# A change to a kernel

A Trainium2 kernel in raw Bass. Each change is traced through the code before it is run; then its result is given, and at the end why.

## The inputs

From the reference program:

~~~python
kernel_name = 'mk_seq_postln_d1_jaxref_r4_5dff55'
~~~

The reference program's inputs, by name, type and shape:

~~~text
L0_attn_x: float32 [4, 1024, 256]
L0_attn_in_proj_w: float32 [768, 256]
L0_attn_in_proj_b: float32 [768]
L0_attn_out_proj_w: float32 [256, 256]
L0_attn_out_proj_b: float32 [256]
L0_ffn_router_weight: float32 [16, 256]
L0_ffn_e_bias: float32 [16]
L0_ffn_gate_w: float32 [16, 128, 256]
L0_ffn_up_w: float32 [16, 128, 256]
L0_ffn_down_w: float32 [16, 256, 128]
L0_ffn_sh_gate_w: float32 [256, 256]
L0_ffn_sh_up_w: float32 [256, 256]
L0_ffn_sh_down_w: float32 [256, 256]
~~~

## The kernel

This version passes the check below. Parts that the changes do not touch are left out, as marked.

~~~python
import concourse.bass as bass
from concourse import mybir
from contextlib import ExitStack
F32 = mybir.dt.float32
F16 = mybir.dt.float16
ALU = mybir.AluOpType
ACT = mybir.ActivationFunctionType
AX = mybir.AxisListType
P = 128
B, S, D = 4, 1024, 256
T = B * S
H, HD = 16, 16
WIN = 64
NE, I, NSH, TOPK = 16, 128, 2, 4
NX = NE + NSH
EPS = 1e-5
CH = 512
NC = T // CH
NT = CH // P
KD = D // P
NH2 = S // CH
WSC = 64.0
BIG = 32768.0
NCB, NHB = 4, 3
HG = 4
# ... lines 26 to 32 stand in the diff
def max_units():
    units = []
    for t in range(S // P):
# ... lines 36 to 43 stand in the diff
NEEDS = [0, next(u for u, (t, _, _, hi, _) in enumerate(UNITS) if t * P >= CH or hi > CH)]
SECOND = next(u for u, (t, *_) in enumerate(UNITS) if t * P >= CH)
TAIL = 4
FIXED = 256
def share(slot):
# ... lines 49 to 54 stand in the diff
    if not (isinstance(value, int) and value <= 0):
        eng.wait_ge(sem, value)
def rounds(eng, n, body):
    body(0, 0, 0)
    body(1, 1, 0)
    with eng.Fori(1, n // 2 - 1) as i:
        body(i * 2, 0, i)
        body(i * 2 + 1, 1, i)
    body(n - 2, 0, n // 2 - 1)
    body(n - 1, 1, n // 2 - 1, last=True)
def attention_moe(nc, x, xT, winT, bqkT, bvr, woutT, bout, rwT, ebias, gwT, uwT, dwT, sgT, suT, sdT, out):
    with ExitStack() as ctx:
        q_dram = nc.dram_tensor("q_dram", [2, B * D // 2, NH2, 2, CH], F16).ap()
        k_dram = nc.dram_tensor("k_dram", [2, B * D // 2, NH2, 2, CH], F16).ap()
        c_dram = nc.dram_tensor("c_dram", [NE, T], F32).ap()
        banks = [ctx.enter_context(nc.psum_tensor(f"bank{i}", [P, CH], F32)) for i in range(8)]
# ... lines 71 to 73 left out
            def sb(name, shape, dt):
                return where.enter_context(nc.sbuf_tensor(prefix + name, shape, dt))
# ... lines 76 to 79 left out
        o_all = keep("o_all", [P, NH2, NR, NT, HG * HD], F32)
        wh, wl = ({"g": keep("g" + part, [P, KD, NX, I], F16), "u": keep("u" + part, [P, KD, NX, I], F16),
                   "d": keep("d" + part, [P, NX, D], F16)} for part in "hl")
        norms = norm_memory(keep)
        with ExitStack() as st:
            att = attention_memory(opener(st, "a_"))
        exps = expert_memory(keep)
        program(nc, ctx, banks, ident, proj, att, norms, exps, o_all, wh, wl, q_dram, k_dram, c_dram, x, xT, winT,
                bqkT, bvr, woutT, bout, rwT, ebias, gwT, uwT, dwT, sgT, suT, sdT, out)
def projection_memory(sb):
    stage = sb("stage", [P, KD, 3 * D], F32)
    winh = sb("winh", [P, KD, 3 * D], F16)
    winl = sb("winl", [P, KD, 3 * D], F16)
    bqk = sb("bqk", [P, 4], F32)
    bqs = sb("bqs", [P, 4], F32)
    bv = sb("bv", [P, NG, HG * HD], F32)
    xf = [sb(f"xf{p}", [P, KD, CH], F32) for p in range(2)]
    xh = [sb(f"xh{p}", [P, KD, CH], F16) for p in range(2)]
    xl = [sb(f"xl{p}", [P, KD, CH], F16) for p in range(2)]
    qkf = [sb(f"qkf{m}", [P, CH], F32) for m in range(4)]
    qk16 = [sb(f"qk16{p}", [P, 2, 4, CH], F16) for p in range(2)]
    return xf, xh, xl, qkf, qk16, stage, winh, winl, bqk, bqs, bv
def norm_memory(sb):
    wo = sb("wo", [P, KD, D], F32)
    woh = sb("woh", [P, KD, D], F16)
    wol = sb("wol", [P, KD, D], F16)
    rwf = sb("rwf", [P, KD, NE], F32)
    rwh = sb("rwh", [P, KD, NE], F16)
    rwl = sb("rwl", [P, KD, NE], F16)
# ... lines 109 to 111 left out
    Oh = sb("Oh", [P, KD, CH], F16)
    Ol = sb("Ol", [P, KD, CH], F16)
# ... lines 114 to 119 left out
    th = sb("th", [P, NT, NE], F32)
    sc = sb("sc", [P, NT, NE], F32)
    vm = sb("vm", [P, NT, NE], F32)
    pr = [sb(f"pr{i}", [P, NT, 4], F32) for i in range(2)]
    rk = sb("rk", [P, NT, 4], F32)
    gt = sb("gt", [P, NT, NE, NE], F16)
    eq = sb("eq", [P, NT, NE, NE], F16)
    lower = sb("lower", [P, NE, NE], F16)
    rank = sb("rank", [P, NT, NE], F32)
    tot = sb("tot", [P, NT], F32)
    cw = sb("cw", [P, NT, NE], F32)
    cT = sb("cT", [NE, CH], F32)
    return (wo, woh, wol, rwf, rwh, rwl, bo, eb, On, Oh, Ol, xb, x1c, z1, st, mv, ve, rstd, mhalf,
# ... lines 133 to 150 stand in the diff
    cb = [sb(f"cb{i}", [P, CH], F32) for i in range(NCB)]
    sg = [sb(f"sg{i}", [P, CH], F32) for i in range(2)]
    hf = [sb(f"hf{i}", [P, CH], F32) for i in range(2)]
    hh = [sb(f"hh{i}", [P, CH], F16) for i in range(NHB)]
    hl = [sb(f"hl{i}", [P, CH], F16) for i in range(NHB)]
    z2 = sb("z2", [P, NT, D], F32)
    oo = sb("oo", [P, NT, D], F32)
    return x1h, x1l, cb, sg, hf, hh, hl, z2, oo
def program(nc, ctx, banks, ident, proj, att, norms, exps, o_all, wh, wl, q_dram, k_dram, c_dram, x, xT, winT,
            bqkT, bvr, woutT, bout, rwT, ebias, gwT, uwT, dwT, sgT, suT, sdT, out):
# ... lines 161 to 167 stand in the diff
    zz = [z1, z2]
    pre = sems("""w_loaded0 w_loaded1 b_loaded w_hi w_lo bias_done ident_zero ident_done ones_done x_loaded0
# ... lines 170 to 176 stand in the diff
        stats_done var_done eps_done rstd_done x1_done x1t_ready x1_hi x1_lo x1_kept lg_ready th_done route_step
        c_done cT_ready cT_done cT_written g_ready u_ready silu_done sc_done h_done hi_done lo_done down_done
        z2_done stats2_done var2_done eps2_done rstd2_done out_ready out_written""", "e_")
    c_loaded = list(sems(" ".join(f"c_loaded{i}" for i in range(NCB)), "e_").values())
    stacked = [[s[f"stacked{half}{p}"] for p in range(2)] for half in range(NH2)]
    negmax = [[s[f"negmax{half}{p}"] for p in range(2)] for half in range(NH2)]
    raw_loaded = [s["raw_loaded0"], s["raw_loaded1"]]
    NM = 6
    pbank = [banks[3 + m % 2] for m in range(4)] + banks[5:7]
    FIRST_S = [[range(*((NU - TAIL) * (n * NM + m + d) // (2 * NM) for d in range(2))) for m in range(NM)]
               for n in range(2)]
# ... lines 188 to 193 stand in the diff
    FIRST = 1 + max(i for i, (qc, kt, _) in enumerate(SLOTS) if qc == 0 or kt < CH // P)
    MAXT, OTT = [FIRST, 1], [HALF[0] + 3, 2]
    gbank, ubank, ybank = banks[0:2], banks[2:4], banks[4:6]
    def nbank(c):
        return banks[0:2] if isinstance(c, int) and c == 0 else banks[6:8]
    LAG = 2
    def kept(c):
        return o_all[:].rearrange("p h (b g) j n -> p (h b) g j n", g=NG)[:, bass.ds(c, 1)].squeeze(1)
    def tiles(a):
        return a[:].rearrange("p j (g n) -> p g j n", g=NG)
    STEPS0 = {2: ["on"], 3: ["ont"], 4: ["y"], 5: ["var"], 6: ["norm"], 7: ["x1t"], 8: ["logits"], 9: ["route0"],
              10: ["route1"], 11: ["route2", "route3"], 12: ["route4"]}
    STEPS = {1: "on", 2: "ont", 3: "y", 4: "var", 6: "norm", 7: "x1t", 8: "logits", 9: "route0", 10: "route1",
# ... lines 207 to 215 left out
    with nc.Block() as block:
        @block.sync
        def _(sp):
# ... lines 219 to 223 left out
                sp.dma_start(stage[:, k, :], winT.rearrange("(k p) n -> p k n", p=P)[:, k])\
                  .then_inc(pre[f"w_loaded{k}"], 16)
            sp.dma_start(bqk[:], bqkT).then_inc(pre["b_loaded"], 16)
            sp.dma_start(bv[:].rearrange("p g n -> p (g n)"), bvr.partition_broadcast(P))\
              .then_inc(pre["b_loaded"], 16)
            load_x(1, 1)
            def project(c, p, k, last=False):
                sp.wait_ge(pre["qk_lo"], c * 4 + 4)
                settle(sp, s["settled"])
                for part in range(2):
                    for m in range(4):
                        dst = (q_dram, k_dram)[m // 2][part, bass.ds(k * (D // 2) + (m % 2) * HD * HG, HD * HG), p]
# ... lines 236 to 245 stand in the diff
                        sp.dma_start(to[at:at + HD], a[0]).then_inc(stacked[half][p], 16)
            def load_raw(n, p):
                wait(sp, s["w_lo"], (n - 1) * 3)
                g, u, d = parts(raw[p])
                if isinstance(n, int) and n < NSH:
                    gs, us = (a.rearrange("(k p) (e i) -> k p e i", p=P, i=I)[:, :, n, :] for a in (sgT, suT))
                    src = sdT.rearrange("(e i) n -> e i n", i=I)[n]
                else:
                    gs, us = (a[:, bass.ds(n - NSH, 1), :].squeeze(1).rearrange("(k p) i -> k p i", p=P)
                              for a in (gwT, uwT))
                    src = dwT[:, bass.ds(n - NSH, 1), :].squeeze(1)
                for kk in range(KD):
                    sp.dma_start(g[:, kk, :], gs[kk]).then_inc(raw_loaded[p], 16)
                    sp.dma_start(u[:, kk, :], us[kk]).then_inc(raw_loaded[p], 16)
# ... lines 260 to 267 stand in the diff
            sp.dma_start(rwf[:], rwT.rearrange("(k p) n -> p k n", p=P)).then_inc(f["w_loaded"], 16)
            sp.dma_start(bo[:], bout.partition_broadcast(P)).then_inc(f["w_loaded"], 16)
# ... lines 270 to 276 stand in the diff
                project(i * 2 + 1, 1, i)
            stack(0, 0, 1)
            for n in range(NSH):
                load_raw(n, n)
            project(NC - 2, 0, NC // 2 - 1)
            put_max(0, 0, 0)
            project(NC - 1, 1, NC // 2 - 1, last=True)
            for p in range(2):
                sp.wait_ge(qk_written[p], 128 * (NC // 2))
            stack(1, 1, 0)
            stack(1, 1, 1)
            def body(G, p, k, last=False):
# ... lines 289 to 291 left out
                if more:
                    sp.wait_ge(s["st_ready"], G * NST + FIRST * HG)
# ... lines 294 to 296 left out
                if more:
                    sp.wait_ge(s["st_ready"], G * NST + NST)
                    stack(G + 2, p, 1)
            rounds(sp, NR, body)
            def load_xb(c):
                wait(sp, f["z_done"], c * 2)
# ... lines 303 to 307 left out
            def load_c(t, e):
# ... lines 309 to 311 left out
                wait(sp, f["sc_done"], t * NE + e - NCB + 1)
                sp.dma_start(cb[e % NCB][:], c_dram[e, bass.ds(t * CH, CH)].partition_broadcast(P))\
                  .then_inc(c_loaded[e % NCB], 16)
            def chunk(t, first=False, last=False):
                for e in range(NE):
                    load_c(t, e)
                    if e == 8 and not first:
# ... lines 319 to 328 left out
            sp.wait_ge(s["pv_done"], NR * NSL)
            sp.wait_ge(s["o_done"], NR * NH2)
            sp.wait_ge(s["w_lo"], NX * 3)
            chunk(0, first=True)
            with sp.Fori(1, NC - 2) as t:
                chunk(t)
            chunk(NC - 2)
            chunk(NC - 1, last=True)
            sp.wait_ge(f["out_ready"], NC * NT)
            sp.dma_start(out[(NC - 1) * CH:, :].rearrange("(j p) n -> p j n", p=P), oo[:])\
              .then_inc(f["out_written"], 16)
            sp.wait_ge(f["out_written"], 16 * NC)
        @block.gpsimd
# ... lines 342 to 359 stand in the diff
                pool.tensor_tensor(xl[p][:], xf[p][:], xh[p][:], op=ALU.subtract).then_inc(pre["x_split"], 1)
            def project(c, p, k, last=False):
                if not last:
                    split_x(c + 1, 1 - p)
                for m in range(4):
                    pool.wait_ge(pre["qk_hi"], c * 4 + m + 1)
                    pool.tensor_tensor(qk16[p][:, 1, m, :], qkf[m][:], qk16[p][:, 0, m, :], op=ALU.subtract)\
                        .then_inc(pre["qk_lo"], 1)
            split_x(0, 0)
            rounds(pool, NC, project)
            pool.memset(mhalf[:], -0.5).then_inc(f["consts"], 1)
            pool.memset(lower[:], 1.0).then_inc(f["consts"], 1)
            pool.wait_ge(f["consts"], 2)
            pool.affine_select(out=lower[:], in_=lower[:], compare_op=ALU.is_gt, fill=0.0, base=0,
                               pattern=[[1, NE], [-1, NE]], channel_multiplier=0).then_inc(f["consts"], 1)
            pool.wait_ge(pre["ones_done"], 1)
            def copy_v(G, p):
                wait(pool, s["pv_done"], (G - 1) * NSL)
                settle(pool, s["settled"])
                pool.tensor_copy(VG[p][:], v_all[:, bass.ds(G, 1), :, :].squeeze(1)).then_inc(s["v_copied"], 1)
# ... lines 380 to 389 stand in the diff
            def add_bo(c):
                pool.wait_ge(f["xb_loaded"], c * 16 + 16)
                for j in range(NT):
                    last_ = pool.tensor_tensor(xb[:, j, :], xb[:, j, :], bo[:], op=ALU.add)
                last_.then_inc(f["xb_done"], 1)
            def rstd_(w, c, var, eps, done):
                pool.wait_ge(var, c * NT + NT)
                settle(pool, s["settled"])
                pool.tensor_scalar(ve[w][:], mv[w][:, :, 1], EPS, None, op0=ALU.add).then_inc(eps, 1)
                pool.wait_ge(eps, c + 1)
                pool.tensor_tensor(rstd[w][:], ve[w][:], mhalf[:], op=ALU.pow).then_inc(done, 1)
            def first_norm(c):
# ... lines 402 to 418 left out
            first_norm(1)
            with pool.Fori(2, NC) as c:
                add_bo(c)
                second_norm(c - 2)
                first_norm(c)
            second_norm(NC - 2)
            second_norm(NC - 1)
        @block.tensor
        def _(pe):
            def scores(G, p, k, u):
                t, piece, lo, hi, heads = UNITS[u]
                bank = sbank[u % 3]
# ... lines 431 to 455 stand in the diff
                    pe.wait_ge(s["v_copied"], G + 1)
                if kt == 0:
                    wait(pe, s["ot_done"], G * NH2 + qc)
                if i in MASKED:
# ... lines 460 to 468 stand in the diff
                pe.wait_ge(s["both_max"], G * NH2 + half + 1)
                if half:
                    pe.wait_ge(s["mT_done"], G * NH2 + 1)
                else:
                    wait(pe, s["o_done"], NH2 * G - 1)
                pe.transpose(aux[0:HG * NT, 0:P], mx[:, 0, half].rearrange("p h t -> p (h t)"), ident[:])\
                  .then_inc(s["mT_ready"], 1)
            def outT(G, qc):
                pe.wait_ge(s["ot_done"], G * NH2 + qc + 1)
                if qc and not (isinstance(G, int) and G == NR - 1):
                    pe.wait_ge(s["mT_done"], (G + 1) * NH2 + NH2)
                else:
                    wait(pe, s["o_done"], G * NH2 + qc)
                for j in range(NT):
                    mm = pe.transpose(aux[:, j * P:j * P + P], OTs[:, j * P:j * P + P], ident[:])
                mm.then_inc(s["ott_ready"], 1)
            def project(c, p, k, last=False):
                pe.wait_ge(pre["x_split"], c + 1)
                for m in range(NM):
                    bank = pbank[m]
                    if m < 4:
                        wait(pe, pre["qk_f32"], c * 4 + m - 1)
                    else:
                        wait(pe, pre["v_done"], c * NT - NT + 2 * (m - 3))
                    for half in range(1 if m < 4 else 2):
                        n = 0
                        for w, xx in ((winh, xh[p]), (winh, xl[p]), (winl, xh[p])):
                            if w is winl and isinstance(c, int) and c == 0:
                                pe.wait_ge(pre["w_lo"], KD)
                            for kk in range(KD):
                                if m < 4:
                                    mm = pe.matmul(bank[:], w[:, kk, m * P:m * P + P], xx[:, kk, :],
                                                   start=(n == 0), stop=(n == 5))
                                else:
                                    lo = (2 * (m - 4) + half) * P
                                    mm = pe.matmul(bank[:, half * D:half * D + D], xx[:, kk, lo:lo + P],
                                                   w[:, kk, 2 * D:3 * D], start=(n == 0), stop=(n == 5))
                                n += 1
                    mm.then_inc(pre["proj_ready"], 1)
                    for u in first_scores(c, m):
                        scores(0, 0, 0, u)
                    if last and m == 1:
# ... lines 511 to 517 stand in the diff
            pe.wait_ge(s["otb_zero"], 1)
            def step(c, what):
                if what == "ont":
                    pe.wait_ge(f["on_copied"], c + 1)
                    if isinstance(c, int) and c == 0:
                        pe.wait_ge(s["max_done"], NR * NU)
                    for k in range(KD):
                        wait(pe, f["x1_lo"], c * KD)
                        wait(pe, f["cT_done"], c)
                        for j in range(NT):
                            mm = pe.transpose(nbank(c)[k][:, j * P:j * P + P], On[:, j, k * P:k * P + P], ident[:])
                        mm.then_inc(f["ont_ready"], 1)
                elif what == "y":
                    pe.wait_ge(f["ont_done"], c * KD + KD)
                    for j in range(NT):
                        i = 0
                        for a, w in ((Oh, woh), (Ol, woh), (Oh, wol)):
                            for k in range(KD):
                                mm = pe.matmul(nbank(c)[j // 2][:, (j % 2) * D:(j % 2) * D + D],
                                               a[:, k, j * P:j * P + P], w[:, k, :], start=(i == 0), stop=(i == 5))
                                i += 1
                    mm.then_inc(f["y_ready"], 1)
                elif what == "x1t":
                    pe.wait_ge(f["x1_done"], c * NT + NT)
                    for k in range(KD):
                        for j in range(NT):
                            mm = pe.transpose(nbank(c)[k][:, j * P:j * P + P], x1c[:, j, k * P:k * P + P], ident[:])
                        mm.then_inc(f["x1t_ready"], 1)
                elif what == "logits":
                    pe.wait_ge(f["x1_lo"], c * KD + KD)
                    for j in range(NT):
                        i = 0
                        for a, w in ((x1h, rwh), (x1l, rwh), (x1h, rwl)):
                            for k in range(KD):
                                mm = pe.matmul(nbank(c)[0][:, j * NE:j * NE + NE],
# ... lines 553 to 555 left out
                    mm.then_inc(f["lg_ready"], 1)
                elif what == "cT":
                    pe.wait_ge(f["c_done"], c + 1)
                    for j in range(NT):
                        mm = pe.transpose(nbank(c)[0][0:NE, j * P:j * P + P], cw[:, j, :], ident[:])
                    mm.then_inc(f["cT_ready"], 1)
            pe.wait_ge(f["w_loaded"], 64)
            pe.wait_ge(f["rw_lo"], 2)
            def body(G, p, k, last=False):
                def some_scores(units):
                    for u, ahead in units:
                        if not ahead:
                            scores(G, p, k, u)
                        elif not last:
# ... lines 570 to 578 stand in the diff
                    if i == MAXT[1]:
                        maxT(G, 1)
                    if i == OTT[1] and not (isinstance(G, int) and G == 0):
                        outT(G - 1, 1)
                    if i == OTT[0]:
                        outT(G, 0)
                    if i == MAXT[0] and not last:
                        maxT(G + 1, 0)
                    if last:
                        for what in STEPS0.get(i, ()):
                            step(0, what)
                weighted(G, p, NSL - 1)
            rounds(pe, NR, body)
            outT(NR - 1, 1)
            def up(t, n):
                N = t * NX + n
                for bank, w, free, ready in ((gbank[n % 2], "g", "silu_done", "g_ready"),
                                             (ubank[n % 2], "u", "h_done", "u_ready")):
                    wait(pe, f[free], N - 1)
                    i = 0
                    for ww, xx in ((wh[w], x1h), (wh[w], x1l), (wl[w], x1h)):
                        for k in range(KD):
                            mm = pe.matmul(bank[:], ww[:, k, n, :], xx[:, k, bass.ds(t * CH, CH)],
                                           start=(i == 0), stop=(i == 5))
                            i += 1
                    mm.then_inc(f[ready], 1)
            def down(t, n):
                pe.wait_ge(f["lo_done"], t * NX + n + 1)
                if n == 0:
                    wait(pe, f["z2_done"], t * NT)
                for j in range(NT):
                    y = ybank[j // 2][:, (j % 2) * D:(j % 2) * D + D]
                    for i, (a, w) in enumerate(((hh, wh["d"]), (hh, wl["d"]), (hl, wh["d"]))):
                        mm = pe.matmul(y, a[n % NHB][:, j * P:j * P + P], w[:, n, :],
                                       start=(n == 0 and i == 0 and j % 2 == 0),
                                       stop=(n == NX - 1 and i == 2), skip_group_check=True)
                mm.then_inc(f["down_done"], 1)
            step(0, "cT")
            pe.wait_ge(f["cT_done"], 1)
            pe.wait_ge(s["exp_done"], NR * NST)
            pe.wait_ge(s["max_done"], NR * NU)
            pe.wait_ge(s["o_done"], NR * NH2)
            pe.wait_ge(s["w_lo"], NX * 3)
            def chunk(t, first=False, last=False):
                for n in range(NX):
# ... lines 624 to 626 left out
                    elif not first:
# ... lines 628 to 630 left out
            chunk(0, first=True)
# ... lines 632 to 637 left out
        def _(act):
# ... lines 639 to 641 left out
                   .then_inc(x_loaded[p], 16)
            def hi_x(c, p, k):
                act.wait_ge(x_loaded[p], k * 16 + 16)
                wait(act, pre["proj_ready"], (c - 1) * NM)
                act.copy(xh[p][:], xf[p][:]).then_inc(pre["x_hi"], 1)
            hi_x(0, 0, 0)
            for k in range(KD):
                act.wait_ge(pre[f"w_loaded{k}"], 16)
                act.mul(winh[:, k, :], stage[:, k, :], WSC).then_inc(pre["w_hi"], 1)
            act.wait_ge(pre["b_loaded"], 32)
            act.mul(bqs[:, 0:2], bqk[:, 0:2], HD ** -0.5).then_inc(pre["bias_done"], 1)
            act.copy(bqs[:, 2:4], bqk[:, 2:4]).then_inc(pre["bias_done"], 1)
            act.wait_ge(pre["bias_done"], 2)
# ... lines 655 to 661 stand in the diff
                    load_x(c + 2, p)
                if not last:
                    hi_x(c + 1, 1 - p, k + p)
                for m in range(4):
                    act.wait_ge(pre["proj_ready"], c * NM + m + 1)
                    wait(act, pre["qk_lo"], c * 4 - 4 + m + 1)
                    scale = (HD ** -0.5 if m < 2 else 1.0) / WSC
                    act.activation(qkf[m][:], pbank[m][:], ACT.Identity, bias=bqs[:, m:m + 1], scale=scale)\
                       .then_inc(pre["qk_f32"], 1)
                    if last and m == 1:
                        mT_copy(0, 0, 0, 0)
            rounds(act, NC, project)
            def split_hi(n, p, k):
# ... lines 675 to 688 stand in the diff
                wait(act, s["ott_ready"], G * NH2 + qc)
                act.copy(OTs[:], otbank[:]).then_inc(s["ot_done"], 1)
            act.wait_ge(f["w_loaded"], 64)
            act.mul(rwh[:], rwf[:], WSC).then_inc(f["rw_hi"], 1)
            act.mul(woh[:], wo[:], WSC).then_inc(f["rw_hi"], 1)
            def step(c, what):
                if what == "on":
                    wait(act, f["ont_ready"], c * KD)
                    for j in range(NT):
                        mm = act.copy(On[:, j, :].rearrange("p (g n) -> p g n", g=NG), kept(c)[:, :, j, :])
                    mm.then_inc(f["on_copied"], 1)
                elif what == "ont":
                    for k in range(KD):
                        act.wait_ge(f["ont_ready"], c * KD + k + 1)
                        wait(act, f["y_ready"], c)
                        act.copy(Oh[:, k, :], nbank(c)[k][:]).then_inc(f["ont_hi"], 1)
                elif what == "x1t":
                    if isinstance(c, int) and c == 0:
                        act.wait_ge(s["v_copied"], NR)
                    for k in range(KD):
                        act.wait_ge(f["x1t_ready"], c * KD + k + 1)
                        act.copy(x1h[:, k, bass.ds(c * CH, CH)], nbank(c)[k][:]).then_inc(f["x1_hi"], 1)
                elif what == "logits":
                    act.wait_ge(f["lg_ready"], c + 1)
                    wait(act, f["c_done"], c)
                    act.activation(th[:].rearrange("p j e -> p (j e)"), nbank(c)[0][:, 0:NT * NE], ACT.Tanh,
                                   scale=0.5 / WSC).then_inc(f["th_done"], 1)
                elif what == "cT":
                    act.wait_ge(f["cT_ready"], c + 1)
                    wait(act, f["cT_written"], c * 16)
# ... lines 719 to 726 stand in the diff
                        out_copy(G, 0)
                    if i == 1 and isinstance(G, int) and G == 0:
                        act.wait_ge(pre["qk_lo"], NC * 4)
                        act.wait_ge(pre["proj_ready"], NC * NM)
                        for q in range(2):
                            act.wait_ge(qk_written[q], 128 * (NC // 2))
                        for n in range(NSH):
                            split_hi(n, n, 0)
                    if i == HALF[0]:
                        split_hi(G + NSH, p, k + 1)
                    if i == MAXT[1]:
                        mT_copy(G, p, k, 1)
                    if i == MAXT[0] and not last:
                        mT_copy(G + 1, 1 - p, k + p, 0)
                    if last:
                        for what in STEPS0.get(i, ()):
                            step(0, what)
            rounds(act, NR, body)
            out_copy(NR - 1, NH2 - 1)
            def silu(t, n):
                N = t * NX + n
                act.wait_ge(f["g_ready"], N + 1)
                wait(act, f["h_done"], N - 1)
                act.activation(sg[n % 2][:], gbank[n % 2][:], ACT.Silu, scale=1.0 / WSC).then_inc(f["silu_done"], 1)
            def high(t, n):
                N = t * NX + n
                act.wait_ge(f["h_done"], N + 1)
                wait(act, f["down_done"], N - NHB + 1)
                act.copy(hh[n % NHB][:], hf[n % 2][:]).then_inc(f["hi_done"], 1)
            step(0, "cT")
            def chunk(t, last=False):
                for n in range(NX):
                    silu(t, n)
                    high(t, n)
                    if n in STEPS and not last:
                        step(t + 1, STEPS[n])
            chunk(0)
            with act.Fori(1, NC - 1) as t:
                chunk(t)
# ... lines 766 to 781 stand in the diff
                dve.wait_ge(s["s_ready"], G * NU + u + 1)
                if u in (0, SECOND):
                    wait(dve, s["mT_ready"], G * NH2 - 1 + (u == SECOND))
                dve.tensor_reduce(mx[:, piece, t // NT, heads[0]:heads[0] + n, t % NT],
                                  sbank[u % 3][:, 0:n * w].rearrange("p (h k) -> p h k", h=n),
                                  AX.X, ALU.max).then_inc(s["max_done"], 1)
            def both(G, half):
                dve.wait_ge(s["max_done"], G * NU + (NU if half else SECOND))
                a, b = (mx[:, n, half, :, 0 if half else NT - 1:NT] for n in range(2))
                dve.tensor_tensor(a, a, b, op=ALU.max).then_inc(s["both_max"], 1)
            def normal(G, qc):
                n = G * NH2 + qc
                dve.wait_ge(s["ott_ready"], n + 1)
                o = aux[:].rearrange("p (j h e) -> p j h e", j=NT, e=32)
                dve.reciprocal(rec[:].unsqueeze(3), o[:, :, :, HD:HD + 1]).then_inc(s["rec_done"], 1)
                dve.wait_ge(s["rec_done"], n + 1)
                dst = o_all[:, qc, bass.ds(G, 1), :, :].squeeze(1)
                for j in range(NT):
                    mm = dve.tensor_tensor(dst[:, j, :].rearrange("p (h d) -> p h d", d=HD), o[:, j, :, 0:HD],
                                           rec[:, j, :].unsqueeze(2).to_broadcast([P, HG, HD]), op=ALU.mult)
                mm.then_inc(s["o_done"], 1)
            def split_lo(n, p):
                for i, (src, hi_, dst) in enumerate(zip(parts(raw[p]), split_of(wh, n), split_of(wl, n))):
                    dve.wait_ge(s["w_hi"], 3 * n + i + 1)
                    dve.scalar_tensor_tensor(dst, src, WSC, hi_, op0=ALU.mult, op1=ALU.subtract)\
                       .then_inc(s["w_lo"], 1)
            def project(c, p, k, last=False):
                if last:
                    both(0, 0)
                for m in range(NM):
                    if m < 4:
                        dve.wait_ge(pre["qk_f32"], c * 4 + m + 1)
                        if m == 0:
                            wait(dve, qk_written[p], k * 128)
                        dve.tensor_copy(qk16[p][:, 0, m, :], qkf[m][:]).then_inc(pre["qk_hi"], 1)
                    else:
                        dve.wait_ge(pre["proj_ready"], c * NM + m + 1)
                        for n in range(2):
                            tile = p * NT + 2 * (m - 4) + n
                            dve.scalar_tensor_tensor(v_all[:, bass.ds(k * NG, NG), tile, 0:HG * HD],
# ... lines 822 to 828 left out
            dve.memset(otbank[:], 0.0).then_inc(s["otb_zero"], 1)
            for n, (lo, w, hi) in enumerate(((rwl, rwf, rwh), (wol, wo, woh))):
                dve.wait_ge(f["rw_hi"], n + 1)
                dve.scalar_tensor_tensor(lo[:], w[:], WSC, hi[:], op0=ALU.mult, op1=ALU.subtract)\
# ... lines 833 to 842 left out
            def norm(w, dst, ready):
                for j in range(NT):
                    dve.tensor_scalar(dst[:, j, :], zz[w][:, j, :], mv[w][:, j, 0:1], rstd[w][:, j:j + 1],
                                      op0=ALU.subtract, op1=ALU.mult).then_inc(ready, 1)
            def step(c, what):
# ... lines 848 to 862 left out
                elif what == "norm":
                    dve.wait_ge(f["rstd_done"], c + 1)
                    wait(dve, f["x1_kept"], c)
# ... lines 866 to 874 left out
            def route(c, part):
                done = [FROM[part]]
# ... lines 877 to 882 left out
                if part == 0:
# ... lines 884 to 890 left out
                elif part == 1:
# ... lines 892 to 894 left out
                elif part == 2:
# ... lines 896 to 908 left out
                elif part == 3:
# ... lines 910 to 913 left out
                else:
# ... lines 915 to 924 left out
                    wait(dve, f["cT_ready"], c)
                    dve.tensor_scalar(cw[:], vm[:], 2.5, None, op0=ALU.mult).then_inc(f["c_done"], 1)
                assert done[0] == (FROM + [0])[part + 1], done
            def body(G, p, k, last=False):
                for i in range(NSL):
                    for u, ahead in share(i):
# ... lines 931 to 947 left out
                    if last:
                        for what in STEPS0.get(i, ()):
                            step(0, what)
            rounds(dve, NR, body)
            normal(NR - 1, NH2 - 1)
            def gated(t, n):
# ... lines 954 to 962 left out
                wait(dve, f["lo_done"], N - 1)
                wait(dve, f["hi_done"], N - 1)
                dve.scalar_tensor_tensor(hf[n % 2][:], ubank[n % 2][:], 1.0 / WSC, sg[n % 2][:],
                                         op0=ALU.mult, op1=ALU.mult).then_inc(f["h_done"], 1)
            def low(t, n):
                N = t * NX + n
                dve.wait_ge(f["hi_done"], N + 1)
                wait(dve, f["down_done"], N - NHB + 1)
# ... lines 971 to 980 left out
            def finish(t, n):
# ... lines 982 to 985 left out
                elif n == LAG + 3:
                    dve.wait_ge(f["rstd2_done"], t + 1)
                    wait(dve, f["out_written"], t * 16)
                    norm(1, oo, f["out_ready"])
            def chunk(t, first=False, last=False):
                for n in range(NX):
                    if not first:
# ... lines 993 to 997 left out
            chunk(0, first=True)
# ... lines 999 to 1003 left out
def halves_first(a):
    return a.reshape(B, NH2, CH, D).swapaxes(0, 1).reshape(T, D)
def kernel(**inputs):
# ... lines 1007 to 1011 left out
    def by_dim(a):
        return a.reshape(NG, HG, HD, *a.shape[1:]).swapaxes(1, 2).reshape(a.shape)
    def by_pair(a):
        return a.reshape(NG, 2, 2, HD, *a.shape[1:]).swapaxes(2, 3).reshape(a.shape)
# ... lines 1016 to 1042 left out
    return r.results[0]["out"].reshape(NH2, B, CH, D).swapaxes(0, 1).reshape(B, S, D)
~~~

## The check

Each version is built for the chip and then run in the instruction-level simulator with its race detector on. The run must end, and the outputs must be finite and agree with the reference within bounds. A version can fail by a data race, a semaphore race, a deadlock, NaN or inf, wrong values, a read of memory that it has not written, or a refusal by the build. The simulator fills memory that was never written with NaN and refuses most reads of bytes that still belong to an earlier tile. The race detector takes semaphore waits and drains, with what follows from them, as order. Queue order serves between TensorE's matmuls and transposes, except in the row-tile case below; on another engine it does not order a compute instruction's write after an earlier compute instruction's read, whatever the distance. It also counts as data races, when nothing orders them, two engines on one PSUM bank and 32-partition quadrant, reads included; two matmuls from different row tiles of one tiling mode into one bank and quadrant; and two Pool instructions in which different Q7 cores both read or both write the same 16 partitions, the cores being counted from each operand's start partition. A wait on an engine's compute instruction covers its earlier compute instructions. Most reads of SBUF or PSUM bytes last written under another tensor's name are refused, padding included.

## Change 1, to the kernel above

~~~diff
--- before.py
+++ after.py
@@ -26,7 +26,7 @@
 NG = H // HG
 NR = B * NG
 VW = HG * (HD + 1)
-MR = 112
+KR = 3 * HD
 SLOTS = [(qc, kt, max(qc * CH, kt * P - WIN)) for qc in range(NH2) for kt in range(S // P)
          if kt * P - WIN < (qc + 1) * CH]
 NSL = len(SLOTS)
@@ -36,8 +36,9 @@
         w = min(P * t + P + WIN, S)
         for piece, (lo, hi) in enumerate([(0, min(w, CH)), (CH, w)]):
             if hi > lo:
-                n = {1: 1, 2: 2, 3: 2}.get(CH // (hi - lo), HG)
-                units += [(t, piece, lo, hi, range(h, h + n)) for h in range(0, HG, n)]
+                firsts = (2, 0) if CH // (hi - lo) > 1 else (2, 0, 3, 1)
+                n = HG // len(firsts)
+                units += [(t, piece, lo, hi, range(h, h + n)) for h in firsts]
     return units
 UNITS = max_units()
 NU = len(UNITS)
@@ -49,6 +50,13 @@
     cols = [(qc + 1) * CH - q0 + FIXED for qc, _, q0 in SLOTS]
     lo, hi = (NU * sum(cols[:n]) // sum(cols) for n in (slot, slot + 1))
     return [((n - TAIL) % NU, n >= TAIL) for n in range(lo, hi)]
+def heads_of(slot):
+    units = share(slot)
+    first = UNITS[units[0][0]][4][0] if units else HG // 2
+    return (0, 2, 1, 3) if first >= HG // 2 else (2, 0, 3, 1)
+HEADS = [heads_of(i) for i in range(NSL)]
+def lane(h):
+    return 64 * (h // 2)
 def settle(eng, sem):
     eng.sem_inc(sem, 1)
 def wait(eng, sem, value):
@@ -133,18 +141,19 @@
             th, sc, vm, pr, rk, gt, eq, lower, rank, tot, cw, cT)
 def attention_memory(sb):
     v_all = sb("v_all", [P, NR, S // P, VW], F32)
-    QS = [sb(f"QS{p}", [P, NH2, HG, CH], F16) for p in range(2)]
+    QS = [sb(f"QS{p}", [P, NH2, HG // 2, CH], F16) for p in range(2)]
     KS = [sb(f"KS{p}", [P, NH2, HG // 2, CH], F16) for p in range(2)]
     VG = [sb(f"VG{p}", [P, S // P, VW], F32) for p in range(2)]
-    idb = sb("idb", [P, P], F16)
-    tri = sb("tri", [P, P], F16)
+    idb = sb("idb", [P, 2, P], F16)
+    tri = sb("tri", [P, 2, P], F16)
+    late = sb("late", [P, 2, P], F16)
     mx = sb("mx", [P, 2, NH2, HG, NT], F32)
     mT = [sb(f"mT{half}", [HG * NT, P], F16) for half in range(NH2)]
     OTs = sb("OTs", [P, CH], F32)
     rec = sb("rec", [P, NT, HG], F32)
     raw = [sb(f"raw{p}", [P, 2 * KD * I + D], F32) for p in range(2)]
     PT = [sb(f"PT{p}", [P, HG, CH], F32) for p in range(2)]
-    return v_all, QS, KS, VG, idb, tri, mx, mT, OTs, rec, raw, PT
+    return v_all, QS, KS, VG, idb, tri, late, mx, mT, OTs, rec, raw, PT
 def expert_memory(sb):
     x1h = sb("x1h", [P, KD, T], F16)
     x1l = sb("x1l", [P, KD, T], F16)
@@ -161,7 +170,7 @@
     def sems(names, prefix):
         return {n: ctx.enter_context(nc.semaphore(prefix + n)) for n in names.split()}
     xf, xh, xl, qkf, qk16, stage, winh, winl, bqk, bqs, bv = proj
-    v_all, QS, KS, VG, idb, tri, mx, mT, OTs, rec, raw, PT = att
+    v_all, QS, KS, VG, idb, tri, late, mx, mT, OTs, rec, raw, PT = att
     (wo, woh, wol, rwf, rwh, rwl, bo, eb, On, Oh, Ol, xb, x1c, z1, st, mv, ve, rstd, mhalf,
      th, sc, vm, pr, rk, gt, eq, lower, rank, tot, cw, cT) = norms
     x1h, x1l, cb, sg, hf, hh, hl, z2, oo = exps
@@ -170,7 +179,7 @@
         x_loaded1 x_hi x_split proj_ready qk_f32 qk_hi qk_lo v_done qk_written0 qk_written1""", "p_")
     x_loaded = [pre["x_loaded0"], pre["x_loaded1"]]
     qk_written = [pre["qk_written0"], pre["qk_written1"]]
-    s = sems("""zeroed stack_zero tri_done stack_const otb_zero stacked00 stacked01 stacked10 stacked11
+    s = sems("""zeroed tri_done stack_const otb_zero stacked00 stacked01 stacked10 stacked11
         negmax00 negmax01 negmax10 negmax11 v_copied s_ready masked max_done both_max mT_ready
         mT_done st_ready exp_done pv_done ot_done ott_ready rec_done o_done raw_loaded0 raw_loaded1 w_hi w_lo settled""", "a_")
     f = sems("""w_loaded consts rw_hi rw_lo on_copied ont_ready ont_hi ont_done xb_loaded xb_done y_ready z_done
@@ -188,6 +197,7 @@
     sbank, stbank, otbank, aux = banks[0:3], banks[3:6], banks[6], banks[7]
     NRAW = 2 * KD + 1
     NST = NSL * HG
+    LAST_MAX = [max(u for u in range(NU) if u % 3 == n) for n in range(3)]
     LAST_OF = [max(u for u in range(NST) if u % 3 == n) for n in range(3)]
     HALF = [max(i for i, sl in enumerate(SLOTS) if sl[0] == qc) for qc in range(NH2)]
     MASKED = [i for i, (_, kt, q0) in enumerate(SLOTS) if kt * P + WIN > q0]
@@ -236,10 +246,9 @@
                         sp.dma_start(dst, qk16[p][:, part, m, :]).then_inc(qk_written[p], 16)
             def stack(G, p, half):
                 for e in range(2):
-                    for dst, src, n, both_at, one_at in ((QS[p], q_dram, HG // 2, 0, 2 * HD),
-                                                         (KS[p], k_dram, 0, HD, 0)):
+                    for dst, src, both_at, one_at in ((QS[p], q_dram, 0, 2 * HD), (KS[p], k_dram, HD, 0)):
                         a = src[:, bass.ds(G * (2 * HD) + e * HD, HD), half].rearrange("s d i t -> s d (i t)")
-                        to = dst[:, half, n * e:n * e + 2, :].rearrange("p i t -> p (i t)")
+                        to = dst[:, half].rearrange("p i t -> p (i t)")
                         at = 64 * e + both_at
                         sp.dma_start(to[at:at + 2 * HD], a).then_inc(stacked[half][p], 16)
                         at = 64 * e + one_at
@@ -260,8 +269,10 @@
                 sp.dma_start(d, src).then_inc(raw_loaded[p], 16)
             def put_max(G, p, half):
                 sp.wait_ge(s["mT_done"], G * NH2 + half + 1)
-                sp.dma_start(QS[p][MR:MR + 1, half, :, :].rearrange("o h t -> o (h t)"), mT[half][:])\
-                  .then_inc(negmax[half][p], 16)
+                for e in range(2):
+                    at, n = 64 * e + KR, HG // 2 * NT
+                    sp.dma_start(QS[p][at:at + 1, half, :, :].rearrange("o i t -> o (i t)"),
+                                 mT[half][n * e:n * e + n]).then_inc(negmax[half][p], 16)
             project(0, 0, 0)
             project(1, 1, 0)
             sp.dma_start(wo[:], woutT.rearrange("(k p) n -> p k n", p=P)).then_inc(f["w_loaded"], 16)
@@ -270,7 +281,7 @@
             sp.dma_start(eb[:], ebias.partition_broadcast(P)).then_inc(f["w_loaded"], 16)
             for p in range(2):
                 sp.wait_ge(qk_written[p], 128)
-            sp.wait_ge(s["stack_const"], 4)
+            sp.wait_ge(s["stack_const"], 2 * len(KS))
             stack(0, 0, 0)
             with sp.Fori(1, NC // 2 - 1) as i:
                 project(i * 2, 0, i)
@@ -342,18 +353,27 @@
         def _(pool):
             pool.memset(idb[:], 0.0).then_inc(s["zeroed"], 1)
             pool.memset(tri[:], 0.0).then_inc(s["zeroed"], 1)
-            pool.wait_ge(s["zeroed"], 2)
-            pool.affine_select(out=idb[:], in_=idb[:], compare_op=ALU.not_equal, fill=BIG, base=0,
-                               pattern=[[-1, P]], channel_multiplier=1).then_inc(s["tri_done"], 1)
-            pool.affine_select(out=tri[:], in_=tri[:], compare_op=ALU.is_ge, fill=-BIG, base=0,
-                               pattern=[[-1, P]], channel_multiplier=1).then_inc(s["tri_done"], 1)
+            pool.memset(late[:], 0.0).then_inc(s["zeroed"], 1)
+            pool.wait_ge(s["zeroed"], 3)
+            for n in range(2):
+                a = idb[:, n, n * 64:n * 64 + 64]
+                pool.affine_select(out=a, in_=a, compare_op=ALU.not_equal, fill=BIG, base=0, pattern=[[-1, 64]],
+                                   channel_multiplier=1).then_inc(s["tri_done"], 1)
+                pool.affine_select(out=tri[:, n, :], in_=tri[:, n, :], compare_op=ALU.is_ge, fill=-BIG, base=64 * n,
+                                   pattern=[[-1, P]], channel_multiplier=1).then_inc(s["tri_done"], 1)
+                pool.affine_select(out=late[:, n, :], in_=late[:, n, :], compare_op=ALU.is_ge, fill=-BIG,
+                                   base=64 * n - 64, pattern=[[-1, P]], channel_multiplier=1)\
+                    .then_inc(s["tri_done"], 1)
+            pool.wait_ge(s["tri_done"], 6)
+            for n in range(2):
+                a = idb[:, n, n * 64:n * 64 + 64]
+                pool.affine_select(out=a, in_=a, compare_op=ALU.not_equal, fill=BIG, base=-64, pattern=[[-1, 64]],
+                                   channel_multiplier=1).then_inc(s["tri_done"], 1)
             pool.memset(ident[:], 0.0).then_inc(pre["ident_zero"], 1)
             pool.memset(v_all[:, :, :, HG * HD:VW], 1.0).then_inc(pre["ones_done"], 1)
             pool.wait_ge(pre["ident_zero"], 1)
             pool.affine_select(out=ident[:], in_=ident[:], compare_op=ALU.not_equal, fill=1.0, base=0,
                                pattern=[[-1, P]], channel_multiplier=1).then_inc(pre["ident_done"], 1)
-            for a in (KS[0], KS[1]):
-                pool.memset(a[:], 0.0).then_inc(s["stack_zero"], 1)
             def split_x(c, p):
                 pool.wait_ge(pre["x_hi"], c + 1)
                 settle(pool, s["settled"])
@@ -380,10 +400,10 @@
             def mask(G, p, i):
                 qc, kt, q0 = SLOTS[i]
                 w = min((qc + 1) * CH, kt * P + WIN) - q0
-                for h in range(0, HG, 2):
-                    pool.wait_ge(s["exp_done"], G * NST + i * HG + h + 2)
+                for n in range(0, HG, 2):
+                    pool.wait_ge(s["exp_done"], G * NST + i * HG + n + 2)
                     settle(pool, s["settled"])
-                    a = PT[(p + i) % 2][:, h:h + 2, 0:w]
+                    a = PT[(p + i) % 2][:, n:n + 2, 0:w]
                     pool.affine_select(out=a, in_=a, compare_op=ALU.is_ge, fill=0.0, base=q0 - (kt * P - WIN),
                                        pattern=[[0, 2], [1, w]], channel_multiplier=-1).then_inc(s["masked"], 1)
             pool.wait_ge(f["w_loaded"], 64)
@@ -431,25 +451,30 @@
                 for half in range(NH2):
                     if u == NEEDS[half]:
                         pe.wait_ge(stacked[half][p], k * 128 + 128)
-                wait(pe, s["max_done"], G * NU + u - 2)
+                wait(pe, s["max_done"], G * NU + (u - 2 if u >= 3 else LAST_MAX[u] - NU + 1))
                 for n, h in enumerate(heads):
                     at = n * (hi - lo)
                     m0, m1 = max(lo, P * t + WIN), hi
-                    mm = pe.matmul(bank[:, at:at + hi - lo], QS[p][0:MR, t // NT, h, t % NT * P:t % NT * P + P],
-                                   KS[p][0:MR, piece, h % 2, 0:hi - lo], start=True, stop=(m1 <= m0))
-                    if m1 > m0:
-                        mm = pe.matmul(bank[:, at + m0 - lo:at + hi - lo], idb[:],
-                                       tri[:, m0 - P * t - WIN:m1 - P * t - WIN], start=False, stop=True)
+                    r, c0, c1 = lane(h), m0 - P * t - WIN, m1 - P * t - WIN
+                    mm = pe.matmul(bank[:, at:at + hi - lo], QS[p][r:r + KR, t // NT, h % 2, t % NT * P:t % NT * P + P],
+                                   KS[p][r:r + KR, piece, h % 2, 0:hi - lo], start=True, stop=(m1 <= m0))
+                    for part in range(2):
+                        f0 = max(c0, 64 * part)
+                        if c1 > f0:
+                            mm = pe.matmul(bank[:, at + f0 - c0 + m0 - lo:at + hi - lo], idb[r:r + 64, part, :],
+                                           tri[r:r + 64, part, f0:c1], start=False, stop=(part == 1 or c1 <= 64))
                 mm.then_inc(s["s_ready"], 1)
-            def scoresT(G, p, k, i, h):
+            def scoresT(G, p, k, i, n):
                 qc, kt, q0 = SLOTS[i]
-                u = i * HG + h
-                if kt == 0 and h == 0:
-                    pe.wait_ge(negmax[qc][p], k * 16 + 16)
+                u, h = i * HG + n, HEADS[i][n]
+                r = lane(h)
+                if kt == 0 and n == 0:
+                    pe.wait_ge(negmax[qc][p], k * 32 + 32)
                 wait(pe, s["exp_done"], G * NST + (u - 2 if u >= 3 else LAST_OF[u] - NST + 1))
                 pe.matmul(stbank[u % 3][:, 0:(qc + 1) * CH - q0],
-                          KS[p][0:MR + 1, kt // NT, h % 2, kt % NT * P:kt % NT * P + P],
-                          QS[p][0:MR + 1, qc, h, q0 - qc * CH:CH], start=True, stop=True).then_inc(s["st_ready"], 1)
+                          KS[p][r:r + KR + 1, kt // NT, h % 2, kt % NT * P:kt % NT * P + P],
+                          QS[p][r:r + KR + 1, qc, h % 2, q0 - qc * CH:CH], start=True, stop=True)\
+                  .then_inc(s["st_ready"], 1)
             def weighted(G, p, i):
                 qc, kt, q0 = SLOTS[i]
                 if i == 0:
@@ -460,9 +485,9 @@
                     pe.wait_ge(s["masked"], (G * len(MASKED) + MASKED.index(i) + 1) * 2)
                 else:
                     pe.wait_ge(s["exp_done"], G * NST + (i + 1) * HG)
-                for h in range(HG):
+                for n, h in enumerate(HEADS[i]):
                     mm = pe.matmul(otbank[32 * h:32 * h + HD + 1, q0 - qc * CH:CH], VG[p][:, kt, h:VW:HG],
-                                   PT[(p + i) % 2][:, h, 0:(qc + 1) * CH - q0], start=(kt == 0),
+                                   PT[(p + i) % 2][:, n, 0:(qc + 1) * CH - q0], start=(kt == 0),
                                    stop=(i in HALF), skip_group_check=True)
                 mm.then_inc(s["pv_done"], 1)
             def maxT(G, half):
@@ -511,7 +536,7 @@
                         maxT(0, 0)
             pe.wait_ge(pre["w_hi"], KD)
             pe.wait_ge(pre["ident_done"], 1)
-            pe.wait_ge(s["tri_done"], 2)
+            pe.wait_ge(s["tri_done"], 9)
             rounds(pe, NC, project)
             pe.wait_ge(pre["qk_f32"], NC * 4)
             pe.wait_ge(pre["v_done"], NC * NT)
@@ -570,9 +595,9 @@
                             scores(G + 1, 1 - p, k + p, u)
                 for i in range(NSL):
                     rest = share(i)
-                    for h in range(HG):
-                        scoresT(G, p, k, i, h)
-                        some_scores(rest[h:h + 1] if h < HG - 1 else ())
+                    for n in range(HG):
+                        scoresT(G, p, k, i, n)
+                        some_scores(rest[n:n + 1] if n < HG - 1 else ())
                     if i:
                         weighted(G, p, i - 1)
                     some_scores(rest[HG - 1:])
@@ -655,7 +680,7 @@
             def mT_copy(G, p, k, half):
                 act.wait_ge(s["mT_ready"], G * NH2 + half + 1)
                 if not (isinstance(G, int) and G == 0):
-                    act.wait_ge(negmax[half][1 - p], (k + p) * 16)
+                    act.wait_ge(negmax[half][1 - p], (k + p) * 32)
                 act.mul(mT[half][:], aux[0:HG * NT, 0:P], -1.0).then_inc(s["mT_done"], 1)
             def project(c, p, k, last=False):
                 if not (isinstance(c, int) and c >= NC - 2):
@@ -675,14 +700,14 @@
                 act.wait_ge(raw_loaded[p], (k + 1) * 16 * NRAW)
                 for src, dst in zip(parts(raw[p]), split_of(wh, n)):
                     act.mul(dst, src, WSC).then_inc(s["w_hi"], 1)
-            def exp(G, p, i, h):
+            def exp(G, p, i, n):
                 qc, kt, q0 = SLOTS[i]
-                u = i * HG + h
+                u = i * HG + n
                 act.wait_ge(s["st_ready"], G * NST + u + 1)
-                if h == 0:
+                if n == 0:
                     wait(act, s["pv_done"], G * NSL + i - 1)
                 w = (qc + 1) * CH - q0
-                act.activation(PT[(p + i) % 2][:, h, 0:w], stbank[u % 3][:, 0:w], ACT.Exp)\
+                act.activation(PT[(p + i) % 2][:, n, 0:w], stbank[u % 3][:, 0:w], ACT.Exp)\
                    .then_inc(s["exp_done"], 1)
             def out_copy(G, qc):
                 act.wait_ge(s["pv_done"], G * NSL + HALF[qc] + 1)
@@ -719,8 +744,8 @@
                     act.copy(cT[:], nbank(c)[0][0:NE, :]).then_inc(f["cT_done"], 1)
             def body(G, p, k, last=False):
                 for i in range(NSL):
-                    for h in range(HG):
-                        exp(G, p, i, h)
+                    for n in range(HG):
+                        exp(G, p, i, n)
                     if i == 0 and not (isinstance(G, int) and G == 0):
                         out_copy(G - 1, NH2 - 1)
                     if i == HALF[0] + 1:
@@ -766,16 +791,16 @@
             chunk(NC - 1, last=True)
         @block.vector
         def _(dve):
-            for a in (QS[0], QS[1]):
-                dve.memset(a[:], 0.0).then_inc(s["stack_zero"], 1)
             for k in range(KD):
                 dve.wait_ge(pre["w_hi"], k + 1)
                 dve.scalar_tensor_tensor(winl[:, k, :], stage[:, k, :], WSC, winh[:, k, :], op0=ALU.mult,
                                          op1=ALU.subtract).then_inc(pre["w_lo"], 1)
             dve.wait_ge(pre["b_loaded"], 32)
-            dve.wait_ge(s["stack_zero"], 4)
             for a in KS:
-                dve.memset(a[96:P], 1.0).then_inc(s["stack_const"], 2)
+                for r in (32, 96):
+                    dve.memset(a[r:r + 32], 1.0).then_inc(s["stack_const"], 1)
+            dve.wait_ge(s["tri_done"], 8)
+            dve.tensor_copy(tri[64:P], late[64:P]).then_inc(s["tri_done"], 1)
             def smax(G, p, u):
                 t, piece, lo, hi, heads = UNITS[u]
                 n, w = len(heads), hi - lo
~~~

### Trace

**Step 1. Hunks in order.**
- Constants: `MR = 112` becomes `KR = 3 * HD` = 48.
- `max_units`: heads per unit and their order; NU, `NEEDS` and `SECOND` follow.
- `heads_of`, `HEADS`, `lane`: new head order per slot; lane is 0 or 64.
- Memory: `QS` halves its head dimension, `idb` and `tri` gain a part dimension, `late` is new.
- Semaphores: `stack_zero` goes; `LAST_MAX` is new.
- `stack`, `put_max`: new destinations; `negmax` now counts 32.
- `stack_const` wait: `2 * len(KS)`.
- Pool: new mask building; KS zeroing removed; `mask` indexes PT by position.
- PE: `scores`, `scoresT`, `weighted`, `tri_done` 9.
- ACT: `negmax` 32, PT by position.
- DVE: QS zeroing removed, KS ones, copy of `late` into `tri`.

**Step 2. Unit counts.** Widths for t=0..7 give units 2, 4, 4, 4+2, 4+2, 4+4, 4+4, 4+4, so NU = 46. `SECOND` = 16, and `NEEDS[1]` = 14 (t=3, piece 1). The four `TAIL` units are 42..45, all t=7, piece 1. Pairs are (2,3) and (0,1), so `heads[0]:heads[0] + n` names a contiguous range, and two heads at 192 columns make 384, which fits a bank.

**Step 3. Does bank reuse survive NU no longer being a multiple of 3?** 46 % 3 = 1. `LAST_MAX` is [45, 43, 44]. At G=1, u=0 waits for 46+45-46+1 = 46, so unit 45 in bank 0 has been reduced. For u=1 the value is 44 (unit 43, bank 1), and for u=2 it is 45 (unit 44). From u=3 on, u-2 covers unit u-3. At G=0 the values are 0, -2 and -1, and `wait` skips them. This is exactly what the new count needs.

**Step 4. Can different row tiles meet in one bank?** The Trainium skill's PSUM page says software must keep writes of different row tiles out of one bank at once. In `scores`, heads of one unit share `r = lane(h)`: (2,3) is 64, (0,1) is 0. The mask matmul uses `idb[r:r + 64, ...]`, the same tile. The next user of that bank is u+3, behind `max_done`, which itself follows `s_ready` of the earlier unit. In `scoresT` successive heads alternate lanes, but `stbank[u % 3]` rotates, and reuse waits for `exp_done` u-2. The projection's earlier use of banks 3..5 is drained by `qk_f32` and `v_done`. Across groups `LAST_OF` serves, with NST = 52. No pair is left to queue order alone.

**Step 5. Stacked operands: are all read rows written?** For e=0, QS rows 0:32 get hi and lo, and rows 32:48 get hi. KS rows 0:16 get hi, and rows 16:48 get hi and lo. The products are hi·hi, lo·hi and hi·lo, as wanted. For e=1 all rows move by 64, and head 2e+i sits at index i = h % 2. `scores` reads 48 rows, all loaded. `scoresT` reads 49: QS row 48 or 112 comes from `put_max`, KS row 48 or 112 from `dve.memset(a[r:r + 32], 1.0)` with r = 32 and 96. Zeros are no longer needed, because the other lane lies outside the operand. Each stack still posts 8 DMAs, which is 128.

**Step 6. Is the memset ordered before the DMA over rows 32:48?** DVE increments `stack_const` four times; SP waits for `2 * len(KS)` = 4 before the first `stack`. Yes.

**Step 7. Max row.** `mT` rows are h*4+t, so e takes rows 8e..8e+7, which are 1024 values for a [1, 1024] destination, in the order i, t, query. Two DMAs make 32. `scoresT` waits for k*32+32. In `mT_copy`, G=1 (p=1, k=0) waits for 32 on `negmax[half][0]`; G=2 (p=0, k=1) waits for 32 on `negmax[half][1]`; G=15 (k=7, p=1) waits for 256. All full counts. The earlier row 48 was read by `scoresT` two groups before, which PE issued ahead of the transpose whose `mT_ready` leads to `mT_done`.

**Step 8. Mask arithmetic.** `idb[:, n, 64n+j]` is BIG where p = j (first pass) and where p = 64+j (second pass, base -64). `tri[p, n, j]` is -BIG where j > p+64n, correct for p < 64. `late` has base 64n-64, correct for p ≥ 64, and is copied into `tri[64:P]`. So each lane has query row 64·part + local row. With t=3, piece 0: c0=0, c1=64; part 0 runs with stop true, part 1 has f0=64 and is skipped. With t=3, piece 1: c0=64, c1=128; part 0 covers 64:128 with stop false, part 1 stops. With t=1: c0=0, c1=128; part 1 covers columns 64:128 only, enough because rows from 64 mask only j ≥ 65. With t=5, piece 0, c1 is negative and neither part runs, while the first matmul has stop true. Output width hi-m0-(f0-c0) equals c1-f0.

**Step 9. Order of building the mask.** `zeroed` 3 precedes the selects. Six selects bring `tri_done` to 6, Pool waits for that, and two more give 8. DVE waits for 8, copies, giving 9; PE waits for 9. No increment other than Pool's can meet 6 or 8. Pool's path up to there waits on nothing outside itself, and DVE's waits before it are on `w_hi` and `b_loaded`, which need only loads and ACT. No cycle forms.

**Step 10. PT order.** `exp` writes position n from the bank that `scoresT` filled with `HEADS[i][n]`; `weighted` reads position n and writes partitions 32h with V of h. `mask` treats positions alike. The permutation is consistent.

**Step 11. Schedule on DVE and PE.** Slot costs total 8384; cumulative shares are 4, 8, 11, 13, 15, 19, 23, and so on. Units 42..45 fall in slot 0, before `MAXT[1]` = 1. Unit 15 of the next group is n=19, in slot 6, before `MAXT[0]` = 9. In the prologue, units 0..20 belong to the first of two chunks, so `both(0, 0)` at the last chunk (16 needed) is satisfied. The body's own `both` calls lie in omitted lines; unit 15 moved from slot 5 to slot 6, and where those calls stand cannot be read.

**Step 12. Do expert buffers now lie over something live?** Assuming allocation in order, attention shrinks, so `z2` and `oo` now cover VG, masks, `mx`, `mT`, `OTs`, `rec` and part of `raw`. `x1h` and `x1l` need 32768 bytes, still inside `v_all` (34816). The later buffers are written only behind PE's expert matmuls, which follow PE's waits on `max_done`, `o_done`, `exp_done` and `w_lo`; the `cb` DMAs wait for `pv_done`. DVE's read of `late` is ordered through `tri_done` 9 and PE. These cover every new overlap.

**Step 13. Weighing.** No fault was found. The riskiest new access is the row-tiled pair of lanes sharing rotating score banks, closed by `LAST_MAX[u] - NU + 1` and the `exp_done` wait. What remains is the unseen place of `both` in DVE's body. The forecast is that the version should pass.

Verdict before the run: it passes the check (chance of passing: 82 in 100).

### Result

The version passed the check. It also gave the right result on a Trainium2 chip.

## Why change 1 passed

A near version failed with a data race:

~~~text
RaceCondition: Serialization hazard (Pool instruction with Q7 core 4 reading SBUF partitions 64-79 then Pool instruction with Q7 core 0 reading SBUF partitions 64-79): the earlier instruction is Pool instruction #16 and engine Pool is only synchronized with Pool instructions through #14 when the current instruction issues; two Q7 cores both reading, or both writing, the same 16 SBUF partitions at the same time can corrupt data and hang the Pool engine (seen on trn2 hardware). Make the Pool engine wait for the earlier instruction's completion before it issues the current one.
Earlier instruction:
[cut]
~~~

From that version to this one:

~~~diff
--- before.py
+++ after.py
@@ -198,4 +198,5 @@
     NRAW = 2 * KD + 1
     NST = NSL * HG
+    LAST_MAX = [max(u for u in range(NU) if u % 3 == n) for n in range(3)]
     LAST_OF = [max(u for u in range(NST) if u % 3 == n) for n in range(3)]
     HALF = [max(i for i, sl in enumerate(SLOTS) if sl[0] == qc) for qc in range(NH2)]
@@ -369,5 +370,4 @@
                 pool.affine_select(out=a, in_=a, compare_op=ALU.not_equal, fill=BIG, base=-64, pattern=[[-1, 64]],
                                    channel_multiplier=1).then_inc(s["tri_done"], 1)
-            pool.tensor_copy(tri[64:P], late[64:P]).then_inc(s["tri_done"], 1)
             pool.memset(ident[:], 0.0).then_inc(pre["ident_zero"], 1)
             pool.memset(v_all[:, :, :, HG * HD:VW], 1.0).then_inc(pre["ones_done"], 1)
@@ -452,5 +452,5 @@
                     if u == NEEDS[half]:
                         pe.wait_ge(stacked[half][p], k * 128 + 128)
-                wait(pe, s["max_done"], G * NU + u - 2)
+                wait(pe, s["max_done"], G * NU + (u - 2 if u >= 3 else LAST_MAX[u] - NU + 1))
                 for n, h in enumerate(heads):
                     at = n * (hi - lo)
@@ -800,4 +800,6 @@
                 for r in (32, 96):
                     dve.memset(a[r:r + 32], 1.0).then_inc(s["stack_const"], 1)
+            dve.wait_ge(s["tri_done"], 8)
+            dve.tensor_copy(tri[64:P], late[64:P]).then_inc(s["tri_done"], 1)
             def smax(G, p, u):
                 t, piece, lo, hi, heads = UNITS[u]
~~~

Moving the upper half of the mask was the easiest place to break this. `late` is built over all 128 partitions, but the copy touches only `tri[64:P]`. In the near version that copy stood on Pool, directly after the second pair of selects on `idb`, with no wait between. Those selects start at partition 0, so core 4 serves partitions 64-79. An operand starting at 64 gives the same partitions to core 0. The message names exactly that: core 4 reading 64-79, then core 0, with instruction #16 unsynchronized. #16 is likely one of those two selects; the message's remainder is cut.

The rule comes from the message: two Q7 cores must not both read, or both write, the same 16 partitions without a completion wait. Here `dve.tensor_copy(tri[64:P], late[64:P])` removes the second Pool reader, and `dve.wait_ge(s["tri_done"], 8)` puts it after all eight selects. PE still waits for 9.

The near version also lacked `LAST_MAX`. With NU = 46, unit 0 of group 1 would wait for 44, although unit 45, in the same bank 0, needs 46. The message does not name that, and a version with only this fault was not run.

The trace in hindsight. Steps 3 and 9 carry the pass. Step 3 closes bank rotation: 46 for `u` = 0. Step 9 traces the `tri_done` counts 6, 8 and 9 correctly, but never asks which Q7 core serves partitions 64-79, so the reason for putting the copy on DVE was missed.

Step 11 is false in "unit 15 moved from slot 5 to slot 6". With the old 45 units, unit 15 is already n = 19 in slot 6. What changed is the last unit before `SECOND`: unit 14 in slot 5 became unit 15 in slot 6.

Step 11's doubt about `both` and step 12's layout rested on left-out lines or an assumption; the pass shows that neither breaks the kernel in the simulator, and the correct chip result agrees. Step 12's list is also inexact: on its own assumption `hl`, not `z2` or `oo`, lies over most of the first `VG` buffer, though it too is written only behind PE's expert matmuls.

To carry over. When a Pool instruction's operand starts at a nonzero partition, map its Q7 cores from that start and compare them with neighbouring Pool instructions starting at 0. When a unit count stops being a multiple of the bank rotation, recompute the wait at the wrap.
